# A change to a kernel

A Trainium2 kernel in raw Bass. Each change is traced through the code before it is run; then its result is given, and at the end why.

## The inputs

From the reference program:

~~~python
kernel_name = 'mk_gnn_resnorm_d2_gnn_r8_86a6dd'
~~~

The reference program's inputs, by name, type and shape:

~~~text
x: float32 [6250, 48]
src: int32 [200000]
dst: int32 [200000]
edge_attr_40: float32 [200000, 40]
edge_weight: float32 [200000]
node_type_119: int32 [6250]
node_vec: float32 [6250]
L1_gnn_W1: float32 [48, 40]
L1_gnn_b1: float32 [48]
L1_gnn_W2: float32 [48, 48]
L1_gnn_b2: float32 [48]
L1_gnn_emb: float32 [119, 32]
L1_gnn_adaptW: float32 [32, 32]
L1_gnn_gamma: float32 [48]
L1_gnn_beta: float32 [48]
~~~

## The kernel

This version passes the check below. Parts that the changes do not touch are left out, as marked.

~~~python
from contextlib import ExitStack, contextmanager
from math import pi
import concourse.bass as bass
from concourse import mybir
F32 = mybir.dt.float32
BF16 = mybir.dt.bfloat16
F16 = mybir.dt.float16
I32 = mybir.dt.int32
U32 = mybir.dt.uint32
ALU = mybir.AluOpType
ACT = mybir.ActivationFunctionType
AX = mybir.AxisListType.X
P = 128
# ... lines 14 to 16 left out
    def __init__(self, engine, sem, base=0):
        self.engine, self.sem, self.base, self.n = engine, sem, base, 0
# ... lines 19 to 24 left out
def gnn(nc, x, src, dst, edge_attr, edge_weight, node_type, node_vec, W1, b1, W2, b2, emb, adaptW, gamma, beta, out):
    N, H = x.shape
    E, R = edge_attr.shape
    G = emb.shape[1]
# ... lines 29 to 31 left out
    SP_ = 125
    SPW = 112
    assert 0 < SPW < SP_ - 1
    ST = E // SP_
    assert SP_ * ST == E
    WD = H + 1 + G
    with ExitStack() as ctx:
        def sb(name, shape, dt=F32, c=ctx):
            return c.enter_context(nc.sbuf_tensor(name, shape, dt))
# ... lines 41 to 43 left out
        def sem(name):
            while name in seen:
                name += "_"
            seen.add(name)
            return nc.alloc_semaphore(name=name)
# ... lines 49 to 75 left out
        HALO = P - AL
        SH = P // AL
        ER = -(-E // P)
        NT = emb.shape[0]
        ZW = 10 * P
        types_of = lambda g: (g * ZW, min((g + 1) * ZW, N))
        WT = 32
        WE = WT * P
        PW = H + 3
# ... lines 85 to 110 left out
        ident_b = sb("ident_b", [P, P], BF16)
# ... lines 112 to 144 left out
        def types_in(eng, zt, q, s_zt):
            a, b = types_of(q)
            eng.dma_start(zt[:, q % 2, 0:b - a], node_type.rearrange("(o n) -> o n", o=1)[:, a:b].to_broadcast([NT, b - a])).then_inc(s_zt[q % 2], 16)
        def setup(edges_in, first_memsets):
# ... lines 149 to 151 left out
            with nc.Block() as block, ExitStack() as c:
# ... lines 153 to 163 left out
                def _(dve):
# ... lines 165 to 181 left out
                    nc.vector.tensor_copy(ident_b[:, :], ident[:, :])
                    nc.vector.tensor_tensor(above_b[:, :], ones[:, :], below[:, :], ALU.subtract)
                    nc.vector.drain()
                    nc.vector.tensor_tensor(above_b[:, :], above_b[:, :], ident_b[:, :], ALU.subtract)
# ... lines 186 to 235 left out
                        pe.wait_ge(s_eTc, n)
                    for i in range(a, b):
                        x_ = nc.tensor.transpose(pt[:, (i - a) * P:(i - a + 1) * P], emb_n[:, i, :], ident[:, :])
                    x_.then_inc(s_eT, 1)
                    pe.wait_ge(s_eTc, n + 1)
                    if n:
                        pe.wait_ge(s_qc, n)
                    for i in range(a, b):
                        x_ = nc.tensor.matmul(pq[:, (i - a) * G:(i - a + 1) * G], eT[:, (i - a) * P:(i - a + 1) * P], awT[:, :])
                    x_.then_inc(s_q, 1)
            def copies(act):
                for n, (a, b) in enumerate(lots):
                    act.wait_ge(s_eT, n + 1)
                    if n:
                        act.wait_ge(s_q, n)
                    nc.scalar.activation(eT[:, 0:(b - a) * P], pt[:, 0:(b - a) * P], ACT.Copy).then_inc(s_eTc, 1)
                    act.wait_ge(s_q, n + 1)
                    nc.scalar.activation(dst_n[:, a:b, H + 1:WD], pq[:, 0:(b - a) * G].rearrange("p (s g) -> p s g", g=G), ACT.Copy).then_inc(s_qc, 1)
            return copies
        def cutoff(name, block, ew, cw, beside=None, behind=None):
            s_arg, s_sin = sem(name + "_arg"), sem(name + "_sin")
            def vector(dve):
                nc.vector.tensor_scalar(cw[:, :], ew[:, :], CUTOFF, None, ALU.min).then_inc(s_arg, 1)
                dve.wait_ge(s_sin, 1)
                nc.vector.tensor_scalar(ew[:, :], ew[:, :], CUTOFF, None, ALU.is_lt)
                nc.vector.tensor_scalar(cw[:, :], cw[:, :], 1.0, 0.5, ALU.add, ALU.mult)
                nc.vector.drain()
                nc.vector.tensor_tensor(cw[:, :], cw[:, :], ew[:, :], ALU.mult)
            @block.scalar
            def _(act):
                if beside:
                    beside(act)
                act.wait_ge(s_arg, 1)
                nc.scalar.activation(cw[:, :], cw[:, :], ACT.Sin, bias=halfpi[0:SP_, :], scale=-pi / CUTOFF).then_inc(s_sin, 1)
# ... lines 270 to 276 stand in the diff
                HI = QC + QC % 2
                KP = NR // 4
                NG = QC // QG
                PAIRS = -(-NB // 2)
                assert KP * 4 == NR and NT <= P and NG * 5 == PAIRS and QC >= 2 * KP // 2
                key_sb = sb("key_sb", [SP_, ST + HALO], I32, c)
                cw = sb("cw", [SP_, ST], F32, c)
                a_i = sb("a_i", [SP_, 2, NR], I32, c)
                a2 = sb("a2", [SP_, 2, NR, 2], BF16, c)
                io_i = sb("i_ioi", [P, P], I32, c)
                io_w = pair_k[:, :, :].rearrange("p n t -> p (n t)").bitcast(I32)[:, 0:NB * WT].rearrange("p (s j) -> p s j", j=WT)
                near = sb("near", [P, QC, P], I32, c)
                ohlo = near[0:SP_, :, :].rearrange("p n e -> p (n e)").bitcast(BF16)[:, 0:2 * KP * P].rearrange("p (u k l) -> p u k l", u=2, l=P)
                ohhi = pair_b[0:SP_, :, :].rearrange("p n t -> p (n t)")[:, 0:NR * HI].rearrange("p (k h) -> p k h", h=HI)
                above = sb("i_above", [P, P], F32, c)
                cnt = sb("cnt", [P, QC], F32, c)
                upto = sb("i_upto", [P, QC], F32, c)
                bound_i = sb("bound_i", [P, QC], I32, c)
                bound = sb("bound", [P, QC], F32, c)
                at_f = sb("at_f", [P, QC], F32, c)
                at_u = sb("at_u", [P, QC], U32, c)
                at_i = sb("at_i", [P, 3, QC], I32, c)
                type_i = sb("i_typei", [P, 1], I32, c)
                type_f = sb("i_typef", [P, 1], F32, c)
                ohz = sb("i_ohz", [NT, 2, ZW], BF16, c)
                etT = sb("i_etT", [G, NT], F32, c)
                tab = sb("i_tab", [NT, 3, 2, G], BF16, c)
                f_i = sb("f_i", [P, QG, P], I32, c)
                lane = sb("lane", [P, QG, P], BF16, c)
                dl = sb("dl", [P, QG, P], F32, c)
                is_d = sb("is_d", [P, 2, QG, P], BF16, c)
                off = sb("off", [P, QG, P], F32, c)
                combo = sb("combo", [P, QG, P], BF16, c)
                degp = sb("degp", [P, QC, GR], F32, c)
                bad = sb("bad", [P, 3], F32, c)
                pair = ew
                bad_row = win.pK
                pP = ps("pP", [P, 2, 1024], BF16, c)
                pC, pZ, pQ = win.pR, win.pG, win.pT
                s_dst, s_src, s_ew, s_et = s_edges
# ... lines 317 to 328 left out
                with nc.Block() as block:
                    def copies(act):
                        for g in range(NG):
                            cols = slice(g * QG * P, (g + 1) * QG * P)
                            act.wait_ge(s_tr, g + 1)
                            for n, to in enumerate((pair_b, pair_k)):
                                nc.scalar.activation(to[:, cols, :], pP[:, n, 0:QG * P].unsqueeze(2).to_broadcast([P, QG * P, 2]),
# ... lines 336 to 342 left out
                    def zero_first(act):
                        act.wait_ge(s_z, 1)
                        act.wait_ge(s_edge, 16 * (2 * SH + 1))
                        for n in range(DG):
                            act.dma_start(stretch(n), zero[:, :].unsqueeze(1)).then_inc(s_zd, 16)
# ... lines 348 to 351 left out
                    cut = cutoff("icut", block, ew, cw, None, behind)
                    @block.sync
                    def _(sp):
# ... lines 355 to 359 left out
                        sp.dma_start(shifted[:, E:ER * P].unsqueeze(0), key_sb[SP_ - 1:SP_, ST:ST + ER * P - E].unsqueeze(1).to_broadcast([1, SH, ER * P - E])).then_inc(s_edge, 16)
# ... lines 361 to 363 left out
                        for q in range(2, NG):
                            sp.wait_ge(s_ohz, q - 1)
                            types_in(sp, zt, q, s_zt)
                        sp.wait_ge(s_deg, 1)
                        with nc.allow_non_contiguous_dma(reason="a word per node"):
                            sp.dma_start(degT.rearrange("(c l d) -> l c d", l=P, d=GR), degp[:, :, :]).then_inc(s_degT, 16)
                        sp.wait_ge(s_st, 32)
                    @block.gpsimd
                    def _(pool):
                        nc.gpsimd.iota(io_i[:, :], pattern=[[1, P]], base=0, channel_multiplier=0).then_inc(s_io, 1)
                        nc.gpsimd.iota(type_i[:, :], pattern=[[0, 1]], base=0, channel_multiplier=1).then_inc(s_io, 1)
# ... lines 375 to 385 left out
                    def _(pe):
# ... lines 387 to 397 left out
                        nc.tensor.transpose(pQ[0:G, 0:NT], et[:, 0, :], ident[0:NT, 0:NT]).then_inc(s_eT, 1)
                        pe.wait_ge(s_eTc, 1)
                        nc.tensor.matmul(pQ[0:NT, P:P + G], etT[:, :], awT[:, :]).then_inc(s_q, 1)
                        pe.wait_ge(s_tab, 1)
                        for g in range(NG):
                            pe.wait_ge(s_pair, g + 1)
                            if g:
                                pe.wait_ge(s_cp[0], g)
                                pe.wait_ge(s_cp[1], g)
                            for n, what in enumerate((lane, combo)):
                                for j in range(QG):
                                    m = nc.tensor.transpose(pP[:, n, j * P:(j + 1) * P], what[:, j, :], ident_b[:, :])
                            m.then_inc(s_tr, 1)
                            for n in range(5 * g, 5 * g + 5):
                                pe.wait_ge(s_ohz, g + 1)
                                if n >= 2:
                                    pe.wait_ge(s_pzc, n - 1)
                                for b in nodes_of(n):
                                    at = b * P - g * ZW
                                    m = nc.tensor.matmul(pZ[:, n % 2, (b % 2) * 6 * G:(b % 2 + 1) * 6 * G], ohz[:, g % 2, at:at + P],
                                                         tab[:, :, :, :].rearrange("p t e g -> p (t e g)"))
                                m.then_inc(s_pz, 1)
                        pe.wait_ge(s_bad, 1)
                        nc.tensor.matmul(bad_row[0:1, 0:3], ones[:, 0:1], bad[:, :]).then_inc(s_badT, 1)
                    @block.vector
                    def _(dve):
                        dve.wait_ge(s_dst, 48)
                        dve.wait_ge(s_src, 48)
                        nc.vector.scalar_tensor_tensor(key_sb[:, :], dst_sb[:, :], 13, src_sb[:, :], ALU.logical_shift_left,
                                                       ALU.bitwise_or).then_inc(s_key, 1)
                        nc.vector.memset(bad[:, :], 0.0)
                        nc.vector.tensor_tensor(above[:, :], ones[:, :], below[:, :], ALU.subtract)
                        dve.wait_ge(s_io, 3)
# ... lines 431 to 436 stand in the diff
                        nc.vector.tensor_scalar(a_i[:, 1, :], dst_sb[:, 0:ST:AL], 8, None, ALU.logical_shift_right)
                        nc.vector.drain()
                        nc.vector.tensor_copy(a2[:, :, :, :], a_i[:, :, :].unsqueeze(3).to_broadcast([SP_, 2, NR, 2]))
                        nc.vector.drain()
                        twos = lambda n, m: io_k[0:SP_, 0:n].rearrange("p (a t) -> p a t", t=2).unsqueeze(1).to_broadcast([SP_, m, n // 2, 2])
                        nc.vector.tensor_tensor(ohhi[:, :, :].rearrange("p k (a t) -> p k a t", t=2), twos(HI, NR),
                                                a2[:, 1, :, :].unsqueeze(2).to_broadcast([SP_, NR, HI // 2, 2]), ALU.is_equal)
                        for q in range(4):
                            if q >= 2:
                                dve.wait_ge(s_lof, q - 1)
                            nc.vector.tensor_tensor(ohlo[:, q % 2, :, :].rearrange("p k (a t) -> p k a t", t=2), twos(P, KP),
                                                    a2[:, 0, q * KP:(q + 1) * KP, :].unsqueeze(2).to_broadcast([SP_, KP, P // 2, 2]),
                                                    ALU.is_equal).then_inc(s_lo, 1)
                        dve.wait_ge(s_lof, 4)
                        nc.vector.tensor_copy(cnt[:, :], pC[:, 0:QC])
                        nc.vector.drain()
                        nc.vector.tensor_tensor_scan(upto[:, :], ones[:, 0:QC], cnt[:, :], 0.0, ALU.mult, ALU.add)
                        nc.vector.drain()
                        nc.vector.tensor_tensor(upto[:, :], upto[:, :], cnt[:, :], ALU.subtract)
                        nc.vector.drain().then_inc(s_pre, 1)
                        dve.wait_ge(s_sum, 1)
                        nc.vector.tensor_scalar(at_f[:, :], pC[:, 64:64 + QC], -1.0, 0.0, ALU.add, ALU.max)
                        nc.vector.drain()
                        nc.vector.drain()
                        nc.vector.tensor_copy(at_i[:, 0, :], at_f[:, :])
                        nc.vector.drain()
                        nc.vector.tensor_scalar(at_i[:, 1, :], at_i[:, 0, :], SH - 1, None, ALU.bitwise_and)
                        nc.vector.tensor_scalar(at_i[:, 2, :], at_i[:, 0, :], SH.bit_length() - 1, None, ALU.logical_shift_right)
                        nc.vector.drain()
                        nc.vector.scalar_tensor_tensor(at_u[:, :], at_i[:, 1, :], float(ER), at_i[:, 2, :], ALU.mult, ALU.add).then_inc(s_at, 1)
                        nc.vector.memset(zero[:, :], 0.0).then_inc(s_z, 1)
                        dve.wait_ge(s_ew, 32)
                        cut(dve)
# ... lines 470 to 472 left out
                        def types(q):
                            a, b = types_of(q)
                            dve.wait_ge(s_zt[q % 2], 16 * (q // 2) + 16)
# ... lines 476 to 479 left out
                            nc.vector.tensor_scalar(ohz[:, q % 2, 0:b - a], zt[:, q % 2, 0:b - a], type_f[0:NT, :], None, ALU.is_equal)
# ... lines 481 to 483 left out
                        nc.vector.tensor_copy(et[:, 1, :], pQ[0:NT, P:P + G])
                        nc.vector.drain()
                        split(dve, [tab[:, t, :, :] for t in range(3)], et[:, :, :], lambda i: nc.vector.drain())
                        nc.vector.drain().then_inc(s_tab, 1)
                        types(1)
                        nc.vector.tensor_tensor(pair[:, 0:ST - 1], dst_sb[:, 0:ST - 1], dst_sb[:, 1:ST], ALU.is_gt)
                        nc.vector.tensor_tensor(bad[0:SP_ - 1, 1:2], dst_sb[0:SP_ - 1, ST - 1:ST], dst_sb[0:SP_ - 1, ST:ST + 1], ALU.is_gt)
# ... lines 491 to 496 left out
                        for g in range(NG):
# ... lines 498 to 502 left out
                            step(nc.vector.tensor_tensor(dl[:, :, :], f_i[:, :, :], bound[:, cols].unsqueeze(2).to_broadcast([P, QG, P]), ALU.subtract))
# ... lines 504 to 524 left out
        def edge_windows(c):
# ... lines 526 to 535 left out
            hid = sb("w_hid", [2 * H + 1, CT // 2, P], F32, c)
            f_i = sb("w_fi", [P, 5, WT], I32, c)
            d_f = sb("w_df", [P, WT], F32, c)
            base_e = sb("w_basee", [P, WT], F32, c)
            same = sb("w_same", [P, WT], BF16, c)
            diag = sb("w_diag", [P, P], BF16, c)
            before = sb("w_before", [P, P], BF16, c)
            label = sb("w_label", [P, 1], F32, c)
            held = sb("w_held", [P, 1], F32, c)
            whole = sb("w_whole", [P, 1], F32, c)
            carry = sb("w_carry", [P, NB], F32, c)
            firsts = sb("w_firsts", [P, NB], F32, c)
            ahead = sb("w_ahead", [P, 1], F32, c)
            meta = sb("w_meta", [P, WT, 3], F32, c)
            inv = sb("w_inv", [P, WT], F32, c)
            sx = sb("w_sx", [P, WT], F32, c)
            sxb = sb("w_sxb", [P, WT], BF16, c)
            dcol = sb("w_dcol", [P, 1], F32, c)
            home = sb("w_home", [P, WT], F32, c)
            rcol = sb("w_rcol", [P, 1], F32, c)
            io_s = sb("w_ios", [P, NB, WT], BF16, c)
            go_on = sb("w_goon", [P, WT], BF16, c)
            oh = sb("w_oh", [P, NB, WT], BF16, c)
            run = sb("w_run", [P, NB, WT], BF16, c)
            tot = sb("w_tot", [P, NB], BF16, c)
            to_here = sb("w_tohere", [P, P], BF16, c)
            rk = sb("w_rk", [P, NB, WT], BF16, c)
            rank = sb("w_rank", [P, WT], F32, c)
            rmax = sb("w_rmax", [P, 1], F32, c)
            pos = sb("w_pos", [P, WT], F32, c)
            slot = sb("w_slot", [P, WT], U32, c)
            pay = sb("w_pay", [P, WT, PW], F32, c)
            pT = ps("w_pT", [P, 512], c=c)
            pH = ps("w_pH", [P, 512], c=c)
# ... lines 570 to 576 stand in the diff
            s_pay, s_free = sem("w_pay"), sem("w_free")
            s_sc = [sem(f"w_sc{q}") for q in range(MC)]
            s_diag, s_lab, s_tot, s_off, s_ch = sem("w_diag"), sem("w_lab"), sem("w_tot"), sem("w_off"), sem("w_ch")
            s_pe, s_pool, s_sp = sem("w_pe"), sem("w_pool"), sem("w_sp")
            last_n = chunks[-1][1] - chunks[-1][0]
            def load_keys(sp, w):
                at = sp.value_load(block_at[0:1, bass.ds(w, 1)], min_val=0, max_val=E - WE)
                sp.wait_ge(s_kf, w + 1)
                sp.sem_inc(s_sp, 1)
                sp.dma_start(kwin[:, :], keyT[bass.ds(at, WE)].rearrange("(p j) -> p j", p=P)).then_inc(s_win, 16)
                sp.dma_start(cwin[:, :], cwT[bass.ds(at, WE)].rearrange("(p j) -> p j", p=P)).then_inc(s_win, 16)
                return at
            def load_attr(sp, w, at):
                sp.wait_ge(s_T, w * MC + MC)
                sp.sem_inc(s_sp, 1)
                sp.dma_start(attr[:, :, :], edge_attr[bass.ds(at, WE), :].rearrange("(p j) f -> p j f", p=P)).then_inc(s_attr, 16)
            def pool_start(pool):
                pool.wait_ge(s_init, 1)
                for n in range(last_n):
                    pool.dma_start(seed[n * P:(n + 1) * P, :], ones[:, 0:4]).then_inc(s_sc[MC - 1], 16)
                pool.wait_ge(s_sc[MC - 1], 16 * last_n)
                pool.sem_inc(s_free, MC - 1)
            def release(pool, w, q):
                v = (q - 1) % MC
                n = 16 * (chunks[v][1] - chunks[v][0])
                pool.wait_ge(s_sc[v], w * n + n)
                pool.sem_inc(s_free, 1)
            def scatter(pool, w, before_each=None, released=False):
                for q, (a, b) in enumerate(chunks):
                    pool.wait_ge(s_pay, w * MC + q + 3)
                    pool.sem_inc(s_pool, 1)
                    for t in range(a, b):
                        if before_each:
                            before_each(t)
# ... lines 611 to 651 left out
            def labels(pe, w):
                pe.wait_ge(s_diag, w + 1)
                nc.tensor.matmul(pR[:, P:2 * P], ones_w[:, :], diag[:, :]).then_inc(s_lab, 1)
            def offsets(pe, w):
                pe.wait_ge(s_tot, w + 1)
                nc.tensor.matmul(pR[:, 0:NB], before[:, :], tot[:, :]).then_inc(s_off, 1)
            def act_start(act):
                act.wait_ge(s_init, 1)
                nc.scalar.activation(hid[:, :, :].rearrange("h t e -> h (t e)"),
                                     ones[0:2 * H + 1, 0:1].to_broadcast([2 * H + 1, CT // 2 * P]), ACT.Copy).then_inc(s_hid, 1)
# ... lines 662 to 694 left out
            def fields(dve, w):
                step = window_chain(dve, w, 0)
                dve.wait_ge(s_win, w * 32 + 32)
                nc.vector.tensor_copy(meta[:, :, 0:1], cwin[:, :].unsqueeze(2))
# ... lines 699 to 706 left out
                step(nc.vector.tensor_scalar(diag[:, :], ident_b[:, :], d_f[:, 0:1], None, ALU.mult))
# ... lines 708 to 721 left out
                step(nc.vector.tensor_copy(pK[:, 0:KS * WT].rearrange("p (s j) -> p s j", j=WT), go_on[:, :].unsqueeze(1).to_broadcast([P, KS, WT])))
# ... lines 723 to 725 left out
                step(nc.vector.tensor_tensor(oh[:, :, :], io_s[:, :, :], sxb[:, :].unsqueeze(1).to_broadcast([P, NB, WT]), ALU.is_equal))
                assert step.n == 6
            def counts(dve, w):
                step = window_chain(dve, w, 6)
                flat = lambda t, a, b: t[:, a:b, :].rearrange("p s j -> p (s j)")
                for a in range(0, NB, KS):
                    b = min(a + KS, NB)
                    x_ = nc.vector.tensor_tensor_scan(flat(run, a, b), pK[:, 0:(b - a) * WT], flat(oh, a, b), 0.0, ALU.mult, ALU.add)
                step(x_)
                dve.wait_ge(s_lab, w + 1)
                nc.vector.scalar_tensor_tensor(before[:, :], pR[:, P:2 * P], label[:, :], to_here[:, :], ALU.is_equal, ALU.mult)
                step(nc.vector.tensor_tensor(firsts[:, :], carry[:, :], run[:, :, WT - 1], ALU.subtract))
                step(nc.vector.scalar_tensor_tensor(tot[:, :], firsts[:, :], last_p[:, :], run[:, :, WT - 1], ALU.mult, ALU.add))
                dve.sem_inc(s_tot, 1)
                assert step.n == 9
            def ranks(dve, w, part):
                step = window_chain(dve, w, {1: 9, 2: 10, 3: 13}[part])
                if part == 1:
                    dve.wait_ge(s_off, w + 1)
                    nc.vector.scalar_tensor_tensor(carry[:, :], pR[:, 0:NB], whole[:, :], run[:, :, WT - 1], ALU.mult, ALU.add)
                    step(nc.vector.tensor_tensor(rk[:, :, :], pR[:, 0:NB].unsqueeze(2).to_broadcast([P, NB, WT]),
                                                 same[:, :].unsqueeze(1).to_broadcast([P, NB, WT]), ALU.mult))
                if part == 2:
                    step(nc.vector.tensor_tensor(rk[:, :, :], rk[:, :, :], run[:, :, :], ALU.add))
                    step(nc.vector.tensor_tensor(rk[:, :, :], rk[:, :, :], oh[:, :, :], ALU.mult))
                    step(nc.vector.tensor_reduce(rank[:, :], rk[:, :, :].rearrange("p s j -> p j s"), AX, ALU.add))
                if part == 3:
                    nc.vector.tensor_reduce(rmax[:, :], rank[:, :], AX, ALU.max)
                    step(nc.vector.scalar_tensor_tensor(pos[:, :], rank[:, :], float(DG), home[:, :], ALU.mult, ALU.add))
                    step(nc.vector.tensor_tensor(rtop[:, :], rtop[:, :], rmax[:, :], ALU.max))
                    assert step.n == 15
            def rows_out(dve, w, q):
                a, b = chunks[q]
                step = window_chain(dve, w, 15 + q)
                dve.wait_ge(s_g, w * MC + q + 2)
                dve.wait_ge(s_free, w * MC + q + 1)
                nc.vector.tensor_copy(pay[:, a:b, H:PW], meta[:, a:b, :])
                nc.vector.tensor_copy(slot[:, a:b], pos[:, a:b])
                step(nc.vector.tensor_tensor(pay[:, a:b, 0:H], pG[:, q % 2, 0:(b - a) * H].rearrange("p (t f) -> p t f", f=H),
                                             meta[:, a:b, 0].unsqueeze(2).to_broadcast([P, b - a, H]), ALU.mult))
                dve.sem_inc(s_pay, 1)
            win = Windows()
            win.turns, win.chunks = MC + 2, MC
# ... lines 769 to 781 stand in the diff
            with ExitStack() as c:
                ohb = sb("ohb", [P, OB, PT, P], BF16, c)
# ... lines 784 to 789 stand in the diff
                s_st = [sem("a_st0"), sem("a_st1")]
                with nc.Block() as block:
                    MARKS = 2 * NBAT
                    @block.sync
                    def _(sp):
                        at_zd = 16 * DG
                        with sp.Fori(0, FILLED) as w:
                            at_w = win.load_keys(sp, w)
                            win.load_attr(sp, w, at_w)
                            sp.wait_ge(s_zd, w * 32 + at_zd)
                            sp.sem_inc(s_clear, 1)
                            for n in range(2):
                                sp.dma_start(stretch(2 * w + DG + n), zero[:, :].unsqueeze(1)).then_inc(s_zd, 16)
                        sp.wait_ge(s_zd, 16 * (DG + 2 * FILLED))
                        sp.wait_ge(s_degT, 16)
                        node_in(sp, x_sb, x, s_node)
                        sp.dma_start(gb[:, 0, :], gamma.rearrange("(o n) -> o n", o=1).to_broadcast([P, H])).then_inc(s_node, 16)
                        sp.dma_start(gb[:, 1, :], beta.rearrange("(o n) -> o n", o=1).to_broadcast([P, H])).then_inc(s_node, 16)
                        with nc.allow_non_contiguous_dma(reason="a word per node"):
                            node_in(sp, mult.rearrange("p (b o) -> p b o", o=1), node_vec.rearrange("(n o) -> n o", o=1), s_node)
                            node_in(sp, z_sb.rearrange("p (b o) -> p b o", o=1), node_type.rearrange("(n o) -> n o", o=1), s_node)
                            sp.dma_start(deg[:, :], degT.rearrange("(b p) -> p b", p=P)).then_inc(s_degT, 16)
                        with sp.Fori(FILLED, W0) as w:
                            at_w = win.load_keys(sp, w)
                            win.load_attr(sp, w, at_w)
                            sp.sem_inc(s_clear, 1)
                        sp.wait_ge(s_degT, 32)
                        sp.wait_ge(s_node, 16 * 8)
                    @block.gpsimd
                    def _(pool):
                        with pool.Fori(0, W0 - 1) as w:
                            pool.wait_ge(s_clear, w + 1)
                            def in_single(t):
                                pool.wait_ge(s_turn, w * MARKS + (10 + t * MARKS // WT))
                                pool.sem_inc(s_poolgo, 1)
                            win.scatter(pool, w, in_single)
# ... lines 826 to 832 stand in the diff
                            nc.vector.tensor_tensor(ohb[:, b % OB, :, :].rearrange("p q (a t) -> p q a t", t=2), twos(P),
                                                    pair_b[:, at, :].unsqueeze(2).to_broadcast([P, PT, P // 2, 2]), ALU.is_equal)
# ... lines 835 to 840 stand in the diff
                                if turn == 0:
                                    win.fields(dve, w)
                                if turn == 3:
                                    win.counts(dve, w)
                                if 8 <= turn < 11:
                                    win.ranks(dve, w, turn - 7)
                                if 11 <= turn < 15:
# ... lines 848 to 853 stand in the diff
                            pe.sem_inc(s_turn, 1)
                            for g in range(2):
                                n = 2 * b + g
                                pe.wait_ge(s_ev, D * (2 * NBAT) + n + 1)
                                for j in range(PT // 2):
                                    m = nc.tensor.matmul(pA[:, n % 2, j * KG:(j + 1) * KG], ohb[:, b % OB, g * (PT // 2) + j, :],
                                                         ohk[:, b % OB, g * (PT // 2) + j, :])
                                m.then_inc(s_grp, 1)
                        with pe.Fori(0, W0) as w:
                            for turn in range(MARKS):
                                batch(2 * w + turn // NBAT, turn % NBAT)
                                if turn % 2 and turn // 2 < win.turns:
                                    win.pe_parts(pe, w, turn // 2)
                                if turn == 0:
                                    win.labels(pe, w)
                                if turn == 4:
                                    win.offsets(pe, w)
                        pe.sem_inc(s_turn, 2 * MARKS)
                    @block.scalar
                    def _(act):
                        for u in range(2):
                            act.dma_start(adjT[u, :, 0:P], zero[:, 0:P // 2].bitcast(BF16)).then_inc(s_st[u], 16)
                        act.sem_inc(s_ev, 2)
                        def block_out(D, u, it, parts):
                            for n in range(2 * NBAT):
                                act.wait_ge(s_grp, D * (2 * NBAT) + n + 1 + 2 * OB)
                                if n == 0:
                                    act.wait_ge(s_st[u], it * 16 + 16)
                                nc.scalar.activation(adj[:, u, :, n * PT:(n + 1) * PT].rearrange("p s (j d) -> p s j d", d=GR),
                                                     pA[:, n % 2, 0:PT // 2 * KG].rearrange("p (j s d) -> p s j d", s=NB, d=GR), ACT.Copy).then_inc(s_ev, 1)
                                if n % 2:
                                    parts(n // 2)
                            act.wait_ge(s_ev, D * (2 * NBAT) + 2 * NBAT + 2)
                            act.dma_start(adjT[bass.ds(D, 1), :, :].rearrange("o p f -> p (o f)"),
# ... lines 888 to 902 left out
        def layer_norm_parts(name, t, tmp):
            s_var, s_std = sem(name + "_var"), sem(name + "_std")
            wide = lambda a: a[:, :].unsqueeze(2).to_broadcast([P, NB, H])
# ... lines 906 to 924 left out
        def propagate(win, h_all):
# ... lines 926 to 930 left out
            with ExitStack() as c:
# ... lines 932 to 947 left out
                wide = lambda a, n: a.unsqueeze(2).to_broadcast([P, n, H])
# ... lines 949 to 1081 left out
        def convolve(agg, dst_h, h_all, spare):
            with ExitStack() as c:
# ... lines 1084 to 1150 left out
                with nc.Block() as block:
                    @block.sync
                    def _(sp):
                        def load_rows(S, u):
                            for g in range(ND // DG):
                                sp.dma_start(rows[:, u, g * DG:(g + 1) * DG, :].rearrange("p d w -> p (d w)").unsqueeze(1),
# ... lines 1157 to 1163 left out
                        def spread_lanes(S, c_, first):
# ... lines 1165 to 1168 left out
                            sp.dma_start(lanes[:, c_, 0:n], laneT[bass.ds(S, 1), 2 * CUT[c_] * P:2 * CUT[c_ + 1] * P].to_broadcast([P, n])).then_inc(s_lb[c_], 16)
# ... lines 1170 to 1204 left out
                    def _(dve):
                        dr = lambda i: nc.vector.drain()
                        def take_ends(S, u, first, turn):
# ... lines 1208 to 1214 left out
                            nc.vector.tensor_copy(sl2[:, u, :, :], rows[:, u, 0:NB, H + 1:H + 2].to_broadcast([P, NB, 2])).then_inc(s_ends, 1)
# ... lines 1216 to 1224 left out
                        nc.vector.tensor_copy(dst_h[:, :, H:W1c], mult[:, :].unsqueeze(2))
                        nc.vector.tensor_tensor(dst_h[:, :, 0:H], x_sb, mult[:, :].unsqueeze(2).to_broadcast([P, NB, H]), ALU.mult)
# ... lines 1227 to 1237 left out
                        twos = io_b[:, :].rearrange("p (a t) -> p a t", t=2)
                        def sources(it, k, i):
# ... lines 1240 to 1243 left out
                            nc.vector.tensor_tensor(ohs[:, c_, 0:n, :].rearrange("p j (a t) -> p j a t", t=2), twos.unsqueeze(1).to_broadcast([P, n, P // 2, 2]),
                                                    sl2[:, u, CUT[c_]:CUT[c_ + 1], :].unsqueeze(2).to_broadcast([P, n, P // 2, 2]), ALU.is_equal).then_inc(s_oh, 1)
# ... lines 1246 to 1329 left out
                    def _(pe):
                        def turn_lanes(S):
                            pe.wait_ge(s_ends, S + 1)
                            nc.tensor.transpose(pLT[0:2 * NB, :], ends[:, :], ident_b[:, :]).then_inc(s_LT, 1)
# ... lines 1334 to 1411 left out
        bcast = lambda a: a[:, :].unsqueeze(2).to_broadcast([P, NB, H])
        def norm0_block(h, tmp, dst_n, store=(), beside=None):
            ln, ln_s = layer_norm_parts("ln0", x_sb[:, :, :], tmp)
            def first_norm(dve):
# ... lines 1416 to 1418 left out
                nc.vector.tensor_copy(dst_n[:, :, H:H + 1], mult[:, :].unsqueeze(2))
# ... lines 1420 to 1444 left out
        def final_block(agg, v, h, tmp, load=None, beside=None, behind=None):
            ln1, ln1s = layer_norm_parts("ln1", v, tmp)
            ln2, ln2s = layer_norm_parts("ln2", h, tmp)
            def last(dve):
                nc.vector.tensor_scalar(s1[:, :], agg[:, :, H], 1e-8, None, ALU.max)
                nc.vector.drain()
                nc.vector.reciprocal(s2[:, :], s1[:, :])
                nc.vector.drain()
                nc.vector.tensor_tensor(v, agg[:, :, 0:H], bcast(s2), ALU.mult)
                nc.vector.drain()
                nc.vector.tensor_tensor(v, v, x_sb[:, :, :], ALU.add)
                nc.vector.drain()
                ln1(dve)
                nc.vector.tensor_tensor(v, v, gb[:, 0, :].unsqueeze(1).to_broadcast([P, NB, H]), ALU.mult)
                nc.vector.drain()
                nc.vector.tensor_tensor(v, v, gb[:, 1, :].unsqueeze(1).to_broadcast([P, NB, H]), ALU.add)
                nc.vector.drain()
                nc.vector.tensor_tensor(h, v, x_sb[:, :, :], ALU.add)
                nc.vector.drain()
                ln2(dve)
            def last_s(act):
                ln1s(act)
                ln2s(act)
            node_block("final", last, last_s, load=load, beside=beside, behind=behind, store=[
                (out[0:(NB - 1) * P, :].rearrange("(b p) w -> p b w", p=P), h[:, 0:NB - 1, :]),
                (out[(NB - 1) * P:N, :], h[0:LAST, NB - 1, :])])
        def fast_path():
            with ExitStack() as c:
                h_all = sb("h_all", [P, ND, H], F32, c)
                with ExitStack() as w:
                    with own_semaphores():
                        win = edge_windows(w)
                        with ExitStack() as pairs:
                            zero = sb("zero", [P, NB * PW], F32, pairs)
# ... lines 1479 to 1484 stand in the diff
                                src_sb = sb("src_sb", [SP_, ST + HALO], I32, first)
                                ew = sb("ew", [SP_, ST], F32, first)
                                et = sb("i_et", [NT, 2, G], F32, first)
                                zt = sb("i_zt", [NT, 2, ZW], I32, first)
                                s_halo = sem("first_halo")
                                s_zt = [sem("first_zt0"), sem("first_zt1")]
                                s_edges = [sem("first_dst"), sem("first_src"), sem("first_ew"), sem("first_et")]
                                def far_halo():
                                    nc.vector.memset(dst_sb[:, ST:ST + HALO], FAR)
                                    nc.vector.memset(src_sb[:, ST:ST + HALO], 0)
                                    nc.vector.drain().then_inc(s_halo, 1)
                                def edges_in(act):
                                    act.wait_ge(s_halo, 1)
                                    for tile, table, s in ((dst_sb, dst, s_edges[0]), (src_sb, src, s_edges[1])):
                                        for a, b in ((0, SPW), (SPW, SP_ - 1)):
                                            act.dma_start(tile[a:b, :], bass.AP(table.tensor, a * ST, [[ST, b - a], [1, ST + HALO]])).then_inc(s, 16)
                                        act.dma_start(tile[SP_ - 1:SP_, 0:ST], table[E - ST:E].rearrange("(o n) -> o n", o=1)).then_inc(s, 16)
                                    for a, b in ((0, SPW), (SPW, SP_)):
                                        act.dma_start(ew[a:b, :], edge_weight.rearrange("(p j) -> p j", p=SP_)[a:b, :]).then_inc(s_edges[2], 16)
                                    act.dma_start(et[:, 0, :], emb).then_inc(s_edges[3], 16)
                                    for q in range(2):
                                        types_in(act, zt, q, s_zt)
# ... lines 1507 to 1515 stand in the diff
                with own_semaphores():
                    convolve(agg, dst_h, h_all, h_all[:, :, :].rearrange("p s f -> p (s f)"))
                with own_semaphores(), ExitStack() as t:
                    tmp, v = sb("f_tmp", [P, NB, H], F32, t), sb("f_v", [P, NB, H], F32, t)
                    beside, behind = order_flags(t)
                    final_block(agg, v[:, :, :], h_all[:, 0:NB, :], tmp[:, :, :], beside=beside, behind=behind)
        def general_path():
            with ExitStack() as c:
                sb_ = lambda name, shape, dt=F32: sb(name, shape, dt, c)
                h_sb, u_sb, v_sb = sb_("h_sb", [P, NB, H]), sb_("u_sb", [P, NB, H]), sb_("v_sb", [P, NB, H])
                g_sb, dinv = sb_("g_sb", [P, NB, H]), sb_("g_dinv", [P, NB])
                zrow = sb_("zrow", [P, NB, H + 1])
                ew, cw = sb_("g_ew", [SP_, ST]), sb_("g_cw", [SP_, ST])
                src_sb, dst_sb = sb_("g_src", [SP_, ST], I32), sb_("g_dst", [SP_, ST], I32)
                kf, ku, su = sb_("kf", [SP_, 1]), sb_("ku", [SP_, 1], U32), sb_("su", [SP_, 1], U32)
                wf, wu, cwc = sb_("wf", [SP_, 1]), sb_("wu", [SP_, 1], U32), sb_("cwc", [SP_, 1])
                diag, eq, dup = sb_("diag", [SP_, SP_]), sb_("eq", [SP_, SP_]), sb_("dup", [SP_, SP_])
                rows, cur = sb_("rows", [SP_, H + 1]), sb_("cur", [SP_, H + 1])
                dstrow, srcrow, prod, ad = sb_("dstrow", [SP_, WD]), sb_("srcrow", [SP_, G]), sb_("prod", [SP_, G]), sb_("ad", [SP_, 1])
                attr, attrT, hid = sb_("attr", [SP_, R]), sb_("attrT", [R, SP_]), sb_("hid", [H + 1, SP_])
                pk, psum_rows, pa, ph, pg = (ps(n, [P, 512], F32, c) for n in ("pk", "psum_rows", "pa", "ph", "pg"))
                def zero_table(name, table, W):
                    s = sem(name)
                    with nc.Block() as block:
                        @block.sync
                        def _(sp):
                            sp.dma_start(nodes(table), zrow[:, :, 0:W]).then_inc(s, 16)
                            sp.wait_ge(s, 16)
                def add_pass(name, table, W, key, other, messages):
                    s_free = sem(name + "_free")
                    s_key = sem(name + "_key")
                    s_go = sem(name + "_go")
                    s_gath = [sem(f"{name}_gath{n}") for n in range(3 if messages else 2)]
# ... lines 1549 to 1642 left out
                with own_semaphores():
                    s_ld, s_z = sem("g_ld"), sem("g_z")
                    with nc.Block() as block:
                        cut = cutoff("gcut", block, ew, cw)
                        @block.sync
                        def _(sp):
                            sp.wait_ge(s_z, 1)
                            node_in(sp, x_sb, x, s_ld)
                            sp.dma_start(src_sb[:, :], src.rearrange("(p j) -> p j", p=SP_)).then_inc(s_ld, 16)
                            sp.dma_start(dst_sb[:, :], dst.rearrange("(p j) -> p j", p=SP_)).then_inc(s_ld, 16)
                            sp.dma_start(ew[:, :], edge_weight.rearrange("(p j) -> p j", p=SP_)).then_inc(s_ld, 16)
# ... lines 1654 to 1662 left out
                with own_semaphores():
                    node_block("ones", fill_ones, store=[(nodes(gT), u_sb[:, :, :])])
                    zero_table("zero_deg", sumT, H)
                    add_pass("deg", sumT, H, dst_sb, src_sb, False)
# ... lines 1667 to 1678 left out
                with nc.Fori(0, STEPS):
                    with own_semaphores():
                        zero_table("zero", sumT, H)
                        add_pass("prop", sumT, H, dst_sb, src_sb, False)
# ... lines 1683 to 1695 left out
                with own_semaphores():
                    zero_table("zero_agg", aggT, H + 1)
                    add_pass("conv", aggT, H + 1, src_sb, dst_sb, True)
# ... lines 1699 to 1721 left out
~~~

## The check

Each version is built for the chip and then run in the instruction-level simulator with its race detector on. The run must end, and the outputs must be finite and agree with the reference within bounds. A version can fail by a data race, a semaphore race, a deadlock, NaN or inf, wrong values, a read of memory that it has not written, or a refusal by the build. The simulator fills memory that was never written with NaN and refuses most reads of bytes that still belong to an earlier tile. The race detector takes semaphore waits and drains, with what follows from them, as order. Queue order serves between TensorE's matmuls and transposes, except in the row-tile case below; on another engine it does not order a compute instruction's write after an earlier compute instruction's read, whatever the distance. It also counts as data races, when nothing orders them, two engines on one PSUM bank and 32-partition quadrant, reads included; two matmuls from different row tiles of one tiling mode into one bank and quadrant; and two Pool instructions in which different Q7 cores both read or both write the same 16 partitions, the cores being counted from each operand's start partition. A wait on an engine's compute instruction covers its earlier compute instructions. Most reads of SBUF or PSUM bytes last written under another tensor's name are refused, padding included.

## Change 1, to the kernel above

~~~diff
--- before.py
+++ after.py
@@ -270,7 +270,7 @@
                 if behind:
                     behind(act)
             return vector
-        def index_edges(pair_k, pair_b, zero, win, io_k, dst_sb, src_sb, ew, et, zt, s_edges, s_zt, s_zd, s_degT):
+        def index_edges(pair_k, pair_b, zero, win, io_k, io_r, dst_sb, src_sb, ew, et, zt, s_edges, s_zt, s_zd, s_degT):
             with ExitStack() as c:
                 NR = ST // AL
                 QG = 5
@@ -431,6 +431,7 @@
                         nc.vector.tensor_copy(bound[:, :], bound_i[:, :])
                         nc.vector.tensor_copy(io_k[:, :], io_i[:, :])
                         nc.vector.tensor_copy(type_f[:, :], type_i[:, :])
+                        nc.vector.tensor_copy(io_r[:, :], type_i[:, :].to_broadcast([P, P]))
                         nc.vector.drain()
                         nc.vector.tensor_tensor(above[:, :], above[:, :], ident[:, :], ALU.subtract)
                         nc.vector.tensor_scalar(a_i[:, 0, :], dst_sb[:, 0:ST:AL], 1, P - 1, ALU.logical_shift_right, ALU.bitwise_and)
@@ -570,7 +571,7 @@
             pG = ps("w_pG", [P, 2, 512], c=c)
             pR = ps("w_pR", [P, 512], c=c)
             pK = ps("w_pK", [P, 512], c=c)
-            KS = 512 // WT
+            KS = (512 - P // 2) // WT
             seed = dram("seed", [CT * P, 4])
             s_init, s_kf, s_win, s_attr = sem("w_init"), sem("w_kf"), sem("w_win"), sem("w_attr")
             s_T, s_aT, s_h, s_hid, s_g = sem("w_T"), sem("w_aT"), sem("w_h"), sem("w_hid"), sem("w_g")
@@ -769,13 +770,14 @@
             win.io_s, win.rtop, win.dtop, win.pT = io_s, rtop, dtop, pT
             win.labels = labels
             win.pG, win.pR, win.pK = pG, pR, pK
+            win.pIO = pK[:, KS * WT:KS * WT + P // 2].bitcast(BF16)
             win.load_keys, win.load_attr = load_keys, load_attr
             win.pool_start, win.scatter, win.release, win.pool_end = pool_start, scatter, release, pool_end
             win.pe_start, win.pe_parts, win.offsets = pe_start, pe_parts, offsets
             win.act_start, win.act_parts = act_start, act_parts
             win.dve_start, win.fields, win.counts, win.ranks, win.rows_out = dve_start, fields, counts, ranks, rows_out
             return win
-        def adjacency(win, pair_k, pair_b, zero, io_k, s_zd, s_degT):
+        def adjacency(win, pair_k, pair_b, zero, io_r, s_zd, s_degT):
             NBAT = 8
             PT = GB // NBAT
             OB = 8
@@ -784,6 +786,7 @@
                 ohk = sb("ohk", [P, OB, PT, KG], BF16, c)
                 adj = sb("adj", [P, 2, NB, P], BF16, c)
                 pA = ps("pA", [P, 2, 512], c=c)
+                s_pio = sem("a_pio")
                 s_clear, s_turn, s_poolgo = sem("a_clear"), sem("a_turn"), sem("a_poolgo")
                 s_node = sem("a_node")
                 s_oh, s_grp, s_ev = sem("a_oh"), sem("a_grp"), sem("a_ev")
@@ -826,7 +829,7 @@
                         win.release(pool, W0 - 1, 0)
                     @block.vector
                     def _(dve):
-                        twos = lambda n: io_k[:, 0:n].rearrange("p (a t) -> p a t", t=2).unsqueeze(1).to_broadcast([P, PT, n // 2, 2])
+                        twos = lambda n: win.pIO[:, 0:n].rearrange("p (a t) -> p a t", t=2).unsqueeze(1).to_broadcast([P, PT, n // 2, 2])
                         def one_hots(D, b):
                             at = bass.ds(D * GB + b * PT, PT)
                             dve.wait_ge(s_grp, D * (2 * NBAT) + 2 * b + 2)
@@ -835,6 +838,7 @@
                             last = nc.vector.tensor_tensor(ohk[:, b % OB, :, :].rearrange("p q (a t) -> p q a t", t=2), twos(KG),
                                                            pair_k[:, at, :].unsqueeze(2).to_broadcast([P, PT, KG // 2, 2]), ALU.is_equal)
                             last.then_inc(s_oh, 1)
+                        dve.wait_ge(s_pio, 1)
                         with dve.Fori(0, W0) as w:
                             for turn in range(MARKS):
                                 one_hots(2 * w + turn // NBAT, turn % NBAT)
@@ -848,6 +852,7 @@
                                     win.rows_out(dve, w, turn - 11)
                     @block.tensor
                     def _(pe):
+                        nc.tensor.transpose(win.pIO, io_r[:, :], ident_b[:, :]).then_inc(s_pio, 1)
                         pe.sem_inc(s_grp, 2 * OB)
                         def batch(D, b):
                             pe.wait_ge(s_oh, D * NBAT + b + 1)
@@ -1479,6 +1484,7 @@
                             pair_k = sb("pair_k", [P, QC * P, 2], BF16, pairs)
                             pair_b = sb("pair_b", [P, QC * P, 2], BF16, pairs)
                             io_k = sb("io_k", [P, P], BF16, pairs)
+                            io_r = sb("io_r", [P, P], BF16, pairs)
                             s_zd, s_degT = sem("first_zd"), sem("first_degT")
                             with ExitStack() as first:
                                 dst_sb = sb("dst_sb", [SP_, ST + HALO], I32, first)
@@ -1507,9 +1513,9 @@
                                 with own_semaphores():
                                     setup(edges_in, far_halo)
                                 with own_semaphores():
-                                    index_edges(pair_k, pair_b, zero, win, io_k, dst_sb, src_sb, ew, et, zt, s_edges, s_zt, s_zd, s_degT)
+                                    index_edges(pair_k, pair_b, zero, win, io_k, io_r, dst_sb, src_sb, ew, et, zt, s_edges, s_zt, s_zd, s_degT)
                             with own_semaphores():
-                                adjacency(win, pair_k, pair_b, zero, io_k, s_zd, s_degT)
+                                adjacency(win, pair_k, pair_b, zero, io_r, s_zd, s_degT)
                         propagate(win, h_all)
                 agg = sb("n_agg", [P, NB, H + 1], F32, c)
                 dst_h = sb("n_dst", [P, NB, H + 1], F32, c)
~~~

### Trace

1. The diff in order.
- `index_edges` takes a new argument `io_r`.
- In its vector block, one added copy `io_r <- type_i` broadcast to [P, P].
- `KS` goes from 512 // 32 = 16 to (512 - 64) // 32 = 14.
- `win.pIO` is a new bf16 view of `pK` columns 448..511.
- `adjacency` takes `io_r` in place of `io_k`.
- New semaphore `s_pio`.
- `twos` in `adjacency` reads `win.pIO` (PSUM) instead of `io_k` (SBUF).
- `dve.wait_ge(s_pio, 1)` is placed before the vector loop.
- The tensor block starts with a transpose of `io_r` into `win.pIO`.
- `io_r` [P, P] BF16 is allocated in `pairs`, and both calls pass it.

2. Values in `io_r`. `type_i` comes from `iota(type_i, pattern=[[0, 1]], base=0, channel_multiplier=1)`, so partition p holds p. The copy casts int32 to bf16 along 128 columns, giving io_r[p, j] = p. Values 0..127 are exact in bf16. Is `type_i` complete when read? The iota increments `s_io`, and `dve.wait_ge(s_io, 3)` stands above; the existing neighbour `type_f <- type_i` reads the same bytes after the same wait. The third increment is in left-out lines, but both printed iotas are on Pool and each increments once. If the three are the only increments, value 3 needs them all. The following `nc.vector.drain()` closes the write. No one else writes `io_r`.

3. The transpose. `nc.tensor.transpose(win.pIO, io_r[:, :], ident_b[:, :])` gives out[m, n] = io_r[n, m] = n. Every partition m then holds 0..127 along the free dimension, which is what `io_k` (a copy of `io_i`, pattern [[1, P]], multiplier 0) held. So the compared values match those of the old operand. Input bf16 and output bf16: the Trainium skill's PSUM page says transposes write the input dtype uncast. The same form already occurs into `pP`, a BF16 PSUM tile.

4. The packing of 2-byte transposes. The PSUM page warns that 2-byte elements are written as 4-byte words in pairs, and go astray with an odd count, a step or an odd start. Here the start is byte 448 * 4 = 1792 of the bank, a multiple of 4; the count is 128, unit step. It ends at 1792 + 256 = 2048, exactly the bank's end. Every pair is an aligned word. The transpose never accumulates, so the bits left in the bank by `bad_row[0:1, 0:3]` cannot add anything. It clears bits in this bank, but no later printed matmul in `adjacency` writes `pK`.

5. Does anything overwrite columns 448..511 while the loop runs? The printed writer is in `fields`: `pK[:, 0:KS * WT]` with KS * WT = 14 * 32 = 448, so columns 0..447. The broadcast shape uses [P, KS, WT], which follows. The reader in `counts` takes `pK[:, 0:(b - a) * WT]` with b - a at most 14, at most column 447. Disjoint from `pIO` by one column boundary. `pe_parts` is left out; the printed `pe` users write `pR`, and `rows_out` reads `pG`.

6. Do smaller scan chunks change results? With NB blocks the loop runs `range(0, NB, 14)`: first a = 0, b = 14; next a = 14, b = min(28, NB); the last is clipped by `min`. Each chunk starts a scan with 0.0, while inside a chunk segment s starts from the previous value times go_on[:, 0]. Were go_on[:, 0] nonzero, segments 1..15 would already be contaminated in the 16-wide version, while its chunk boundary at 16 would not be. In a kernel that passes, each value must restart at each s, so moving the boundary to 14 is neutral. The line that sets column 0 of `go_on` is left out. `step(x_)` is attached to the last scan, and a wait on it covers the earlier ones. The assertion `step.n == 9` counts steps, not scans, so it stays true.

7. Operand legality in `one_hots`. `tensor_tensor` has in0 = `pIO` in PSUM, in1 = `pair_b` or `pair_k` in SBUF, and output `ohb`/`ohk` in SBUF. Only one tensor input is in PSUM, which is the limit the PSUM page states. Reads from PSUM may be any dtype at a multiple of the element size; 1792 is one. Shape: `pIO[:, 0:n]` becomes [P, n/2, 2], then [P, PT, n/2, 2]; for n = P it is 64 pairs, for KG KG/2 pairs. Same dimensions as with `io_k`. In `counts`, the scan still has one PSUM input, `pK`; `oh` is SBUF.

8. Bank collision: PE writes the bank of `pK`, DVE reads and writes it. Is there a DVE access before the transpose ends? In the adjacency block the first vector lines printed are the definitions and `dve.wait_ge(s_pio, 1)`; the loop with `one_hots` and `fields` follows. `then_inc(s_pio, 1)` is on the transpose itself, so it fires on completion. After that PE does not return to this bank in the printed lines; ACT reads `pA` there. Within DVE, `pIO` reads and `pK` writes touch different bytes on one engine.

9. Order against the previous block. The transpose has no wait and reads `io_r` and `ident_b`, and rewrites the bank last used as `bad_row`. `io_r` was drained on DVE, and the index block has closed; `pair_b`, written by ACT there, is likewise read by DVE in `adjacency` with no printed wait, so the block end has to act as a barrier for the passing kernel. `bad_row`'s reader is in left-out lines of the closed block. On the PE queue, two writes to the bank are in queue order anyway.

10. Semaphores and progress. `s_pio` gets one increment and one wait for 1, before any loop, so no second value arises. The PE transpose precedes `pe.sem_inc(s_grp, 2 * OB)` and waits for nothing, so DVE is released. After that the chain `s_grp` → `one_hots` → `s_oh` → `batch` is unchanged.

11. Names and ownership. The bytes of `pIO` are written and read through a bitcast of the same tensor `w_pK`, so the last-writer name agrees. `io_r` lives in `pairs`, which encloses both calls. `io_k` is still used inside `index_edges` by its own `twos`, and its removal from `adjacency`'s arguments leaves only the rewritten lambda there.

12. Space. `io_r` adds 256 bytes per partition over the index phase; the total cannot be formed from the printed lines. PSUM gains no tile.

13. Weighing. No fault is found. The riskiest new access is the DVE read of `pIO` in the bank that `fields` rewrites; `KS * WT` = 448 closes the overlap and `dve.wait_ge(s_pio, 1)` closes the order. What remains is the unseen SBUF margin and unseen uses of `pK`. The forecast is a pass.

Verdict before the run: it passes the check (chance of passing: 85 in 100).

### Result

The version passed the check.

## Why change 1 passed

A near version failed with a data race:

~~~text
PsumBankConflict: PSUM bank conflict (core 0): DVE READ(w_pR) and the earlier PE WRITE(w_pR) both use PSUM bank 4, partitions 0-31, and nothing orders them: the earlier instruction is PE instruction #219 and engine DVE is only synchronized with PE instructions through #210.
Prior Instruction I-1771 :  PE Matmult wait:S[w_diag]>=R[PE_tmp_1768] out=[dt.float32@w_pR_set+128:[[512, 128], [1, 128]]] in=[dt.bfloat16@w_diag_set:[[128, 128], [1, 128]], dt.bfloat16@ones_w_set:[[128, 128], [1, 128]]] start_tensor_calc=True stop_tensor_calc=True tile_size=(128, 128) tile_position=(0, 0)  update:S[w_lab]++1
[cut]
~~~

From that version to this one:

~~~diff
--- before.py
+++ after.py
@@ -572,5 +572,5 @@
             pR = ps("w_pR", [P, 512], c=c)
             pK = ps("w_pK", [P, 512], c=c)
-            KS = 512 // WT
+            KS = (512 - P // 2) // WT
             seed = dram("seed", [CT * P, 4])
             s_init, s_kf, s_win, s_attr = sem("w_init"), sem("w_kf"), sem("w_win"), sem("w_attr")
@@ -771,5 +771,5 @@
             win.labels = labels
             win.pG, win.pR, win.pK = pG, pR, pK
-            win.pIO = pR[:, 2 * P:2 * P + P // 2].bitcast(BF16)
+            win.pIO = pK[:, KS * WT:KS * WT + P // 2].bitcast(BF16)
             win.load_keys, win.load_attr = load_keys, load_attr
             win.pool_start, win.scatter, win.release, win.pool_end = pool_start, scatter, release, pool_end
~~~

The riskiest choice is which PSUM bank holds the iota that DVE reads in every `one_hots`. The deciding rule, from the skill's PSUM page and the check, is that two engines on one bank and quadrant collide even at different columns when nothing orders them.

`win.pIO = pK[:, KS * WT:KS * WT + P // 2].bitcast(BF16)` puts it in the `w_pK` bank. In the printed loop only DVE uses that bank: `fields` writes columns 0..447 and `counts` reads them. PE's one write there in `adjacency`, the transpose, ends before the loop by `dve.wait_ge(s_pio, 1)`. `KS` = 14 keeps columns 448..511 out of the `go_on` copy.

The near version placed `pIO` at `pR[:, 2 * P:2 * P + P // 2]`. PE writes that bank in the loop: `labels` into columns 128..255, `offsets` into `pR[:, 0:NB]`. The message names the `w_diag` matmul at `w_pR_set+128`, unordered with a DVE read of `w_pR`. The read is likely a `one_hots` after `fields`: its `s_grp` wait reaches only eight batches back because PE starts with `pe.sem_inc(s_grp, 2 * OB)`, and `dve.wait_ge(s_lab, w + 1)` comes only in `counts` at turn 3. On the chip this pairing raises `PSUM_COLLISION` when the two accesses overlap in time, by that page; not run there.

The trace in hindsight. Step 8 decided it: DVE waits for the transpose, and no printed PE line returns to the `pK` bank; step 5 adds the 448-column boundary. Steps 2, 5, 6 and 9 rested partly on left-out lines: the third `s_io` increment, `pe_parts`, column 0 of `go_on`, and the reader of `bad_row`. The pass settles these for the simulator, as it does the SBUF margin left open in step 12. The trace did not set `pK` against `pR`, though step 5 noted that the printed PE users write `pR`.

To carry over. When a constant read all through a loop moves into spare columns of a PSUM bank, list every engine that touches that bank inside the loop; where another engine shares the bank and quadrant, disjoint columns do not help, but waits that order each of its accesses against the reading engine's accesses, those before it and those after it, do, or a move to a bank that no other engine touches in the loop.
